# A change to a kernel

A Trainium2 kernel in raw Bass. Each change is traced through the code before it is run; then its result is given, and at the end why.

## The inputs

From the reference program:

~~~python
kernel_name = 'mk_gnn_resnorm_d2_gnn_r32_6052f0'
~~~

The reference program's inputs, by name, type and shape:

~~~text
x: float32 [3125, 128]
src: int32 [103125]
dst: int32 [103125]
edge_attr_20: float32 [103125, 20]
edge_weight: float32 [103125]
L0_gnn_W_in: float32 [128, 128]
L0_gnn_b_in: float32 [128]
L0_gnn_Wf1: float32 [20, 128]
L0_gnn_bf1: float32 [128]
L0_gnn_Wf2: float32 [128, 128]
L0_gnn_bf2: float32 [128]
L0_gnn_Wo1: float32 [128, 128]
L0_gnn_bo1: float32 [128]
L0_gnn_Wo2: float32 [128, 128]
L0_gnn_bo2: float32 [128]
L1_gnn_W1_w: float32 [128, 128]
L1_gnn_W1_b: float32 [128]
L1_gnn_W2_w: float32 [128, 128]
L1_gnn_W2_b: float32 [128]
L1_gnn_Watt_w: float32 [128, 128]
L1_gnn_Watt_b: float32 [128]
L1_gnn_a: float32 [256, 1]
~~~

## The kernel

This version passes the check below. Parts that the changes do not touch are left out, as marked.

~~~python
import math
from contextlib import ExitStack
import concourse.bass as bass
from concourse import mybir
F32 = mybir.dt.float32
BF16 = mybir.dt.bfloat16
I32 = mybir.dt.int32
I16 = mybir.dt.int16
U8 = mybir.dt.uint8
ALU = mybir.AluOpType
ACT = mybir.ActivationFunctionType
AX = mybir.AxisListType.X
P = 128
N, D = 3125, 128
NB = -(-N // P)
NP = NB * P
CB = 5
NC = NB // CB
CN = CB * P
Q = 126
# ... lines 21 to 23 left out
WG = 1024
# ... lines 25 to 40 left out
GP = GB * KT
# ... lines 42 to 44 left out
SC = 7
# ... lines 46 to 53 left out
RW = D + 1
GS = (0, 21, 42, 60, 70, 80, 87, 94, NG)
NS = len(GS) - 1
KS = (8, 8, 7, 4, 4, 3, 3, 3)
LOOPS = [(max(0, (GS[s] * WG * N // E - 16) // P), min(NB, (GS[s + 1] * WG * N // E + 16) // P + 1)) for s in range(NS)]
LOOPS[NS - 1] = (NB - CB, NB)
KF = [[KS[s] + (LOOPS[s][0] <= w < LOOPS[s][1]) for w in range(NB)] for s in range(NS)]
KM = max(KS) + 1
SEG = [g * TG for g in GS]
TS = [SEG[s + 1] - SEG[s] for s in range(NS)]
# ... lines 64 to 66 left out
OBS = [-(-NB // (512 // (RB[b + 1] - RB[b]))) for b in range(NRB)]
R2 = 32 + NB
RMAX = 24
# ... lines 70 to 75 stand in the diff
LAG_END, LEAD_END = 6, 3
LN2 = 0.6931471805599453
EPS = 1e-5
# ... lines 79 to 85 left out
def build(nc, a, out):
    ctx = ExitStack()
    with ctx:
        def sb(name, shape, dt=F32):
            return ctx.enter_context(nc.sbuf_tensor(name, shape, dt))
        def sem(name):
            return ctx.enter_context(nc.semaphore(name))
        def sems(name, n):
            return [sem(f"{name}{k}") for k in range(n)]
        def dram(name, shape, dt=F32):
            return nc.dram_tensor(name, shape, dt).ap()
        table = [dram(f"edge_rows{s}", [(TS[s] + KS[s] + 1) * P, RW]) for s in range(NS)]
# ... lines 98 to 108 left out
        ps_d = ctx.enter_context(nc.psum_tensor("ps_d", [P, 2, 512], F32))
# ... lines 110 to 120 left out
        ones_row = sb("ones_row", [1, 512])
# ... lines 122 to 127 left out
        wo2 = sb("wo2", [P, D])
# ... lines 129 to 139 left out
        c2row = sb("c2row", [1, D])
# ... lines 141 to 147 left out
        last_away = sb("last_away", [P, NB, KS[NS - 1] + 1])
        added = sems("added", XR)
        def scattered(r, halves):
            return 16 * sum(min(TQ, REAL - k * TQ) for k in range(r, halves, XR))
# ... lines 152 to 155 left out
        LK = KS[NS - 1]
        LATE_TILES = NB * LK + CB
        LATE_AT = [w * LK + max(0, w - (NB - CB)) for w in range(NB + 1)]
        LATE_K = [KF[NS - 1][w] for w in range(NB)]
        CHUNK_K = [LATE_K[c * CB] for c in range(NC)]
        assert LATE_AT[NB] == LATE_TILES and all(LATE_K[w] == CHUNK_K[w // CB] for w in range(NB))
        late = yard[:, 0:LATE_TILES * RW].rearrange("p (t d) -> p t d", d=RW)
        late_in = sems("late_in", NC)
        def last_base(eng, w):
# ... lines 165 to 171 stand in the diff
            return edges.enter_context(nc.sbuf_tensor(name, shape, dt))
        win_i = held("win_i", [P, NWIN], I32)
        win_off = held("win_off", [P, NWIN])
        src_col = held("src_col", [P, NT], I32)
        lo_f = held("lo_f", [P, NT])
        pos = held("pos", [P, NT], I32)
        bases = held("bases", [1, NS * NB], I32)
        bases_f = held("bases_f", [1, NS * NB])
        tot_row = held("tot_row", [1, NS * NB])
        tot_all = held("tot_all", [P, NS * NB])
        rounds = held("rounds", [1, 1], I32)
        passes = held("passes", [1, 1], I32)
        slot = held("slot", [P, NS, KM])
        away = held("away", [P, NS, NB, KM])
# ... lines 186 to 202 left out
        def off_slots():
            for s in range(NS):
                k = KS[s] + 1
                ins = nc.vector.tensor_tensor(away[:, s, :, 0:k], slot[:, s, 0:k].unsqueeze(1).to_broadcast([P, NB, k]),
# ... lines 207 to 218 left out
        def plots(first):
            at = [first]
            def plot(shape, dt=F32, size=4):
                rows, count = shape[0], math.prod(shape[1:])
                words = -(-count * size // 4)
                flat = yard[0:rows, at[0]:at[0] + words]
                at[0] += words
                assert at[0] <= YARD
                if dt is not F32:
                    flat = flat.bitcast(dt)[:, 0:count]
                if len(shape) == 2:
                    return flat
                names = "abc"[0:len(shape) - 1]
                return flat.rearrange(f"p ({' '.join(names)}) -> p {' '.join(names)}",
                                      **{n: k for n, k in zip(names, shape[1:])})
            return plot, at
        plot, after = plots(0)
# ... lines 236 to 240 left out
        lo_in = early([NG, WG], I32)
        hi_in = early([NG, WG], I32)
        own = plot([P, NB, P])
# ... lines 244 to 249 stand in the diff
        over = plot([1, RMAX])
        extra_r = plot([1, 1])
        h3_end = plot([P, CB, 3 * D], BF16, 2)
        plot, after = plots(0)
# ... lines 254 to 262 left out
        plot, after = plots(shared)
        dst7 = plot([P, SC, P], I32)
# ... lines 265 to 288 left out
        plot, _ = plots(shared)
        under = plot([P, 2 * SC, NK], BF16, 2).rearrange("p (u c) n -> p u c n", u=2)
        plot, _ = plots(shared + 5 * SC * P)
# ... lines 292 to 295 left out
        plot, after = plots(shared)
# ... lines 297 to 300 left out
        plot, _ = plots(paired)
# ... lines 302 to 305 left out
        f_in = sems("f_in", 2)
        dst_in = sems("dst_in", 2)
        win_in = sems("win_in", 2)
# ... lines 309 to 323 left out
        def own_product(b, k, bank):
            t0, n = span_of(b)
            w0, nw = own_windows(b, k)
            nc.tensor.matmul(bank[:, 0:nw * n], tri_bf[:], win1[:, w0:w0 + nw, t0:t0 + n], start=True, stop=False,
                             skip_group_check=True)
# ... lines 329 to 332 left out
        def own_picked(b, k, bank):
            t0, n = span_of(b)
            w0, nw = own_windows(b, k)
# ... lines 336 to 343 left out
        with ExitStack() as prep:
            def tmp(name, shape, dt=F32):
                return prep.enter_context(nc.sbuf_tensor(name, shape, dt))
# ... lines 347 to 369 left out
            x_in = sem("x_in")
# ... lines 371 to 388 left out
            made = sem("r_made")
# ... lines 390 to 401 left out
            def _(sp):
                sp.dma_start(x_t[:], a["x_t"]).then_inc(x_in, 16)
                sp.dma_start(w_in[:], a["L0_gnn_W_in"]).then_inc(x_in, 16)
                sp.dma_start(b_in_b[:], a["L0_gnn_b_in"].partition_broadcast(P)).then_inc(x_in, 16)
# ... lines 406 to 449 left out
            def _(act):
# ... lines 451 to 459 left out
                def split_cf(k):
                    act.wait_ge(small, 14 + k)
                    left = (cf_row, cf_left, cf_left)[k]
                    nc.scalar.activation(cf_split[:, k, :, :], left[:].unsqueeze(1).to_broadcast([1, TQ, D]),
                                         ACT.Copy).then_inc(cf_ready, 1)
                def high_h(c):
                    act.wait_ge(h_here, c + 1)
                    nc.scalar.activation(h3(c)[:, :, 0:D], h_sum[:, c % 2, :, :],
                                         ACT.Copy).then_inc(h_hi, 1)
                def middle_h(c):
                    act.wait_ge(h_rest, c + 1)
                    nc.scalar.activation(h3(c)[:, :, D:2 * D], h_left[:, c % 2, :, :],
                                         ACT.Copy).then_inc(h_mid, 1)
# ... lines 473 to 487 left out
            def _(pool):
# ... lines 489 to 492 left out
                nc.gpsimd.affine_select(out=ident[:], in_=ident[:], compare_op=ALU.not_equal, fill=1.0, base=0,
                                        pattern=[[-1, P]], channel_multiplier=1).then_inc(pool_made, 1)
                nc.gpsimd.iota(iota_i[:], [[1, P]], base=0, channel_multiplier=0).then_inc(pool_made, 1)
                nc.gpsimd.iota(pcol_i[:], [[1, 1]], base=0, channel_multiplier=1).then_inc(pool_made, 1)
                nc.gpsimd.iota(win_i[:], [[WN, NWIN]], base=0, channel_multiplier=0).then_inc(pool_made, 1)
                nc.gpsimd.memset(tri_bf[:], 1.0).then_inc(made, 1)
                nc.gpsimd.memset(before_w[:, :, :], 1.0).then_inc(made, 1)
                nc.gpsimd.memset(ones_col[:], 1.0).then_inc(made, 1)
                nc.gpsimd.memset(tile_n[:, :, :], 0.0).then_inc(made, 1)
                nc.gpsimd.memset(first_2[:, :], 0.0).then_inc(made, 1)
                nc.gpsimd.memset(sel_w[:, :, :], 0.0).then_inc(made, 1)
# ... lines 504 to 510 stand in the diff
                pool.wait_ge(rk, 3)
                pool.wait_ge(made, 10)
                nc.gpsimd.affine_select(out=sel_w[:, :, :], in_=sel_w[:, :, :], compare_op=ALU.not_equal, fill=256.0,
                                        base=0, pattern=[[1, NB], [0, P]], channel_multiplier=-1).then_inc(made, 1)
                pool.wait_ge(made, 11)
                nc.gpsimd.affine_select(out=sel_w[:, :, :], in_=sel_w[:, :, :], compare_op=ALU.not_equal, fill=1.0,
                                        base=32, pattern=[[1, NB], [0, P]], channel_multiplier=-1).then_inc(made, 1)
                nc.gpsimd.memset(agg_t[:], 0.0).then_inc(agg_zero, 1)
            @block.tensor
            def _(pe):
# ... lines 521 to 528 left out
                pe.wait_ge(x_in, 48)
                h_chunk(0)
                h_chunk(1)
                pe.wait_ge(made, 10)
# ... lines 533 to 580 left out
                pe.wait_ge(made, 12)
# ... lines 582 to 593 left out
            def _(dve):
# ... lines 595 to 604 left out
                def rows_h(c):
# ... lines 606 to 609 left out
                    nc.vector.tensor_tensor(h_sum[:, c % 2, :, :], h_bank(c).rearrange("p (b d) -> p b d", d=D),
                                            b_in_b[:].unsqueeze(1).to_broadcast([P, CB, D]), ALU.add).then_inc(h_here, 1)
# ... lines 612 to 645 left out
                dve.wait_ge(x_in, 48)
# ... lines 647 to 657 left out
                dve.wait_ge(made, 10)
# ... lines 659 to 706 left out
                for s in range(NS):
                    t = slice(SEG[s], SEG[s + 1])
                    ins = nc.vector.scalar_tensor_tensor(first_n[:, t], run_n[:, t], seg_base[:, s:s + 1], tile_nt[:, t],
# ... lines 710 to 717 left out
                dve.wait_ge(made, 10)
# ... lines 719 to 745 left out
        with ExitStack() as conv:
            def tmp(name, shape, dt=F32):
                return conv.enter_context(nc.sbuf_tensor(name, shape, dt))
# ... lines 749 to 755 left out
            pos_now = tmp("pos_now", [P, XR, TQ], I32)
            back = tmp("back", [P, BR, KM, RW])
            back_lo = tmp("back_lo", [P, 4, KM])
            back_one = tmp("back_one", [P, 2, QT_LATE, P])
            wide_one = back_one[:, :, :, :].rearrange("p u k n -> p (u k) n")
# ... lines 761 to 764 left out
            onehot_done = sem("onehot_done")
            win_used = sem("win_used")
            wh_done = sem("wh_done")
# ... lines 768 to 774 stand in the diff
            back_out = sem("back_out")
            g_in = sem("g_in")
# ... lines 777 to 790 left out
            c_out = sems("c_out", 2)
# ... lines 792 to 804 left out
            m_off = sem("m_off")
            m_one = sem("m_one")
# ... lines 807 to 812 stand in the diff
                size = QT_LATE if k >= LATE else QT
                room_left, pieces = size, []
                while room_left and n < len(WINDOWS):
                    s, w = WINDOWS[n]
                    if k < min(2 * GS[s + 1] + (LAG_END if s == NS - 2 else LAG), NH):
                        break
                    if k0 == 0:
                        FIRST_HALF.append(k)
                    t = min(room_left, KF[s][w] - k0)
                    pieces.append((n, s, w, k0, k0 + t, size - room_left))
                    room_left -= t
                    k0 += t
                    if k0 == KF[s][w]:
                        LAST_SET.append(len(SETS))
                        n, k0 = n + 1, 0
                if pieces:
                    SETS.append((k, pieces))
# ... lines 830 to 836 stand in the diff
            iota_pairs = ps_d[:, 1, P:P + (P + KW) // 2]
            iota_lo_ps = iota_pairs.bitcast(BF16)[:, 0:P]
# ... lines 839 to 897 left out
            def one_hots(buf, pair, lo_numbers, key_numbers):
                at = pair if isinstance(pair, slice) else bass.ds(pair, GP)
# ... lines 900 to 909 left out
            def counts(buf):
                for b in range(GB):
                    for k in range(KT):
                        mm = nc.tensor.matmul(count_bank[:, b * KW:(b + 1) * KW], oh_lo[:, buf, b * KT + k, :],
                                              oh_key[:, buf, b * KT + k, :], start=k == 0, stop=k == KT - 1,
                                              skip_group_check=True)
# ... lines 916 to 918 left out
            def base_of(eng, s, w):
                at = w + s * NB
                return value(eng, bases[0:1, bass.ds(at, 1)], TS[s] * P)
            def sources(s, base, k):
                return table[s][bass.ds(base, k * P), :].rearrange("(k p) d -> p k d", p=P)
            block = steps.enter_context(nc.Block())
            @block.sync
            def _(sp):
# ... lines 927 to 933 left out
                    sp.dma_start(h_win[:, i % 2, :], h_rows[window(first, 0), :]).then_inc(win_in[i % 2], 16)
                def load_back(n):
# ... lines 936 to 946 stand in the diff
                    sp.dma_start(src7, a["src7"]).then_inc(e7_in, 16)
                def store_counts(t):
# ... lines 949 to 951 left out
                at = {"loaded": 0, "stored": 0}
                def one_window(groups):
                    loaded, stored = at["loaded"], at["stored"]
# ... lines 955 to 976 left out
                def more_windows():
# ... lines 978 to 984 left out
                    with sp.Fori(0, NG) as i:
                        sp.wait_ge(x_done, i + 1)
                        stand_alone(sp)
                        at = bass.ds(i * WG, WG)
                        sp.dma_start(f_t[0:RBF, 0, :], a["f_t"][:, at]).then_inc(g_in, 16)
                        sp.dma_start(dst_bc[0:3 * WN, 0, :], dst16[at].partition_broadcast(3 * WN)).then_inc(g_in, 16)
# ... lines 991 to 994 left out
                def whole_round(n, segments=NS):
                    for s in range(segments):
                        with sp.Fori(0, NB) as w:
                            base = base_of(sp, s, w)
                            sp.dma_start(back[:, 0, 0:KS[s], :], sources(s, base, KS[s])).then_inc(m_in, 16)
# ... lines 1000 to 1017 left out
                with sp.If(n_win < 2):
# ... lines 1019 to 1022 left out
                    with sp.If(n_round > 1):
                        sp.wait_ge(back_out, len(SETS))
# ... lines 1025 to 1028 left out
                with sp.If(n_pass > 1):
                    with sp.Fori(1, n_pass) as k:
                        sp.wait_ge(l_key, k * len(BANKS))
                        stand_alone(sp)
                        with sp.Fori(0, NB) as t:
                            at = k * NB + t
                            sp.dma_start(stage[:, 0:1, :, :], c_tab[bass.ds(t, 1)].rearrange("a p h n -> p a h n")).then_inc(l_in, 16)
                            sp.wait_ge(l_add, at * TGR + (1 - NB) * TGR)
                            sp.dma_start(c_tab[bass.ds(t, 1)].rearrange("a p h n -> p a h n"),
                                         stage[:, 0:1, :, :]).then_inc(l_out, 16)
                            sp.wait_ge(l_mask, at + 1 - NB)
                            sp.dma_start(m_tab[bass.ds(t, 1)].rearrange("a p h n -> p a h n"),
                                         linked_now[:, 0:1, :, :]).then_inc(l_out, 16)
                            sp.wait_ge(l_out, at * 32 + (1 - NB) * 32)
# ... lines 1043 to 1050 left out
            def _(pe):
# ... lines 1052 to 1056 left out
                def gather(j, bank, rows, first_window):
                    for q in range(TQ):
                        mm = nc.tensor.matmul(ps_wh[:, bank, 1, q * D:(q + 1) * D], onehot_t[:, j, q * P:(q + 1) * P],
                                              rows, start=first_window and q == 0, stop=False,
                                              skip_group_check=True)
# ... lines 1062 to 1089 left out
                    own_product(b, k, ps_d[:, n % 2, :]).then_inc(own_mm, 1)
                def sums(m):
                    pe.wait_ge(back_made, m + 1)
# ... lines 1093 to 1099 stand in the diff
                    if r == 0:
                        pe.wait_ge(r7_made, 7)
                        pe.wait_ge(cs, 2)
# ... lines 1103 to 1105 left out
                    if r == 1:
                        pe.wait_ge(cs, CS_HIGH)
                        for c in range(SC):
                            at = (SC - 1 - c) * P
                            mm = nc.tensor.matmul(ps_d_flat[0:1, at:at + P], low[:, c:c + 1], anti, start=True, stop=True)
                    if r == 2:
                        pe.wait_ge(cs, CS_RUN)
                        for c in range(SC):
                            nc.tensor.matmul(ps_d[:, 0, c:c + 1], high_run[0:1, c * P:(c + 1) * P], ones_row[:, 0:1],
# ... lines 1115 to 1233 left out
            def _(act):
# ... lines 1235 to 1304 left out
                def more_windows():
                    act.wait_ge(lo_made, 2)
                    count_all()
                    with act.Fori(0, NG) as i:
# ... lines 1309 to 1313 left out
                        for j in range(2):
                            weighted_h(j, j, lambda q: bass.ds(i * TG + j * TQ + q, 1)).then_inc(h_copied, 1)
                            put_lo(j, bass.ds(i * TG + j * TQ, TQ)).then_inc(lo_put, 1)
# ... lines 1317 to 1330 left out
            def _(dve):
# ... lines 1332 to 1362 left out
                def compare(out, lo, count, numbers):
                    return nc.vector.tensor_tensor(out, lo.unsqueeze(2).to_broadcast([P, count, P]),
                                                   numbers.unsqueeze(1).to_broadcast([P, count, P]), ALU.is_equal)
# ... lines 1366 to 1373 left out
                def back_ones(m):
                    if m >= 2:
# ... lines 1376 to 1385 stand in the diff
                    ones.then_inc(back_made, 1)
                def rank_part(n):
# ... lines 1388 to 1398 left out
                def table_link(ins):
                    tabled[0] += 1
                    ins.then_inc(rk, 1)
                    dve.wait_ge(rk, tabled[0])
# ... lines 1403 to 1407 left out
                def ranges_part(r):
# ... lines 1409 to 1468 left out
                    if r == 8:
# ... lines 1470 to 1472 left out
                        for b, n in ((0, NK // 2 + 1), (1, NK // 2)):
                            s = b * (NK // 2 + 1)
                            ins = nc.vector.tensor_tensor(spans[:, s:s + n], ps_d[:, b, 0:n], below[:, s:s + n],
# ... lines 1476 to 1500 left out
                def into(m):
                    dve.wait_ge(back_sum, m + 1)
                    if m:
                        dve.wait_ge(back_out, m)
                    rows = [w for n, s, w, k0, k1, o in SETS[m][1]]
                    runs = [c for c in range(len(rows)) if c == 0 or rows[c] == 0] + [len(rows)]
                    for c0, c1 in zip(runs, runs[1:]):
                        o = agg_t[:, rows[c0] * P:(rows[c0] + c1 - c0) * P]
                        ins = nc.vector.tensor_tensor(o, acc(c0, c1 - c0), o, ALU.add)
                    ins.then_inc(back_out, 1)
                def rest_of_tables():
# ... lines 1512 to 1522 stand in the diff
                    table_link(ins)
                    for s in range(NS):
                        w0, w1 = LOOPS[s]
                        ins = nc.vector.tensor_scalar(share[:, s * NB + w0:s * NB + w1], share[:, s * NB + w0:s * NB + w1],
                                                      -1.0 / KS[s], None, ALU.add)
                    table_link(ins)
                    table_link(nc.vector.tensor_reduce(share_top, share, AX, ALU.max))
                    table_link(nc.vector.tensor_scalar(over, round_n, share_top[0:1, 0:1], None, ALU.is_lt))
                    table_link(nc.vector.tensor_reduce(extra_r, over, AX, ALU.add))
                    table_link(nc.vector.tensor_scalar(rounds[:], extra_r, 1.0, None, ALU.add))
# ... lines 1533 to 1570 left out
                def more_windows():
# ... lines 1572 to 1578 left out
                    with dve.Fori(0, NG) as i:
# ... lines 1580 to 1585 left out
                        with dve.Fori(0, n_win) as w:
                            dve.wait_ge(win_used, i * n_win + w + 1)
                            onehot(0, 0, bass.ds(i, 1), bass.ds(w, 1))
                            onehot(1, 0, bass.ds(i, 1), bass.ds(w, 1)).then_inc(onehot_done, 1)
# ... lines 1590 to 1596 left out
                def whole_round(n, segments=NS):
                    for s in range(segments):
                        with dve.Fori(0, NB) as w:
                            dve.wait_ge(m_in, (n + w + s * NB) * 16 + 16)
                            off_window(back_lo[:, 0, 0:KS[s]],
                                       away[:, s, bass.ds(w, 1), 0:KS[s]].rearrange("p a k -> p (a k)"),
                                       back[:, 0, 0:KS[s], D]).then_inc(m_off, 1)
# ... lines 1604 to 1608 left out
                            nc.vector.tensor_tensor(o, acc(0), o, ALU.add).then_inc(m_out, 1)
# ... lines 1610 to 1629 left out
                with dve.If(n_win > 1):
# ... lines 1631 to 1633 left out
                    w0, w1 = LOOPS[NS - 1]
                    past(NS - 1, slice((NS - 1) * NB + w0, (NS - 1) * NB + w1), 1).then_inc(m_past, 1)
# ... lines 1636 to 1638 left out
                with dve.If(n_win < 2):
                    n_round = value(dve, rounds[0:1, 0:1], RMAX + 1, 1)
                    one_window(range(MID, HALVES + 2))
                    dve.wait_ge(back_out, len(SETS))
                    with dve.If(n_round > 1):
                        for s in range(NS):
                            w0, w1 = LOOPS[s]
# ... lines 1646 to 1651 left out
                with dve.If(n_pass > 1):
                    with dve.Fori(1, n_pass) as k:
# ... lines 1654 to 1664 left out
                        with dve.Fori(0, NB) as t:
                            at = k * NB + t
                            dve.wait_ge(l_in, at * 16 + (1 - NB) * 16)
# ... lines 1668 to 1678 left out
            def _(pool):
# ... lines 1680 to 1682 left out
                def range_tables():
# ... lines 1684 to 1687 left out
                    nc.gpsimd.affine_select(out=anti, in_=anti, compare_op=ALU.not_equal, fill=1.0, base=1 - P,
                                            pattern=[[1, P]], channel_multiplier=1).then_inc(r7_made, 1)
                    nc.gpsimd.memset(ones_bf, 1.0).then_inc(r7_made, 1)
                    nc.gpsimd.iota(blk_i, [[1, NK]], base=0, channel_multiplier=0).then_inc(r7_made, 1)
                    nc.gpsimd.iota(tid_i, [[P, SC]], base=0, channel_multiplier=1).then_inc(r7_made, 1)
                    nc.gpsimd.iota(three_i, [[KT, MAXP]], base=KT, channel_multiplier=0).then_inc(r7_made, 1)
                    nc.gpsimd.iota(key_i, [[1, KW]], base=0, channel_multiplier=0).then_inc(r7_made, 1)
# ... lines 1695 to 1734 left out
        x1 = room[:, 0, :].rearrange("p (b d) -> p b d", d=D)
# ... lines 1736 to 1742 left out
        ln_eps = sb("ln_eps", [P, 1])
# ... lines 1744 to 1785 left out
        with ExitStack() as nodes:
            def tmp(name, shape, dt=F32):
                return nodes.enter_context(nc.sbuf_tensor(name, shape, dt))
            bent = gates[:, :].rearrange("p (a k n) -> p a k n", a=5, k=2)
            n_abs = bent[:, 0, :, :]
            n_log = bent[:, 1:3, :, :]
            n_pos = bent[:, 3:5, :, :]
# ... lines 1793 to 1799 stand in the diff
            b1_b = tmp("b1_b", [P, MR])
            s2_lows = tmp("s2_lows", [P, NC])
# ... lines 1802 to 1831 left out
            late_lo = tmp("late_lo", [P, 2, CB, LK + 1])
            late_one = mask_room[:, 0:8 * CB * (LK + 1) * P].bitcast(F32).rearrange("p (u t n) -> p u t n", u=2, n=P)
# ... lines 1834 to 1836 left out
            y = x1[0:Q, :, :]
            x_in = sem("x_node_in")
# ... lines 1839 to 1845 stand in the diff
            late_sum = sem("late_sum")
            late_out = sem("late_out")
            z_mm = sem("z_mm")
            z_sum = sem("z_sum")
            stats_done = sem("stats_done")
            rough = sem("rough")
            refine = sem("refine")
# ... lines 1853 to 1856 left out
            xt_zero = sem("xt_zero")
# ... lines 1858 to 1869 left out
            c_here = sems("c_here", CR)
# ... lines 1871 to 1896 left out
            def part_of(n, c, b):
                return n[:, c % 2, :, :].rearrange("p k n -> p (k n)")[:, b * Q:(b + 1) * Q]
            z_flat = ps_v_flat
            turn_flat = ps_d_flat
            def acc(c):
                return ps_wh[:, 0, :, :].rearrange("p a n -> p (a n)")[:, 0:CB * P]
# ... lines 1903 to 1909 left out
            def _(sp):
# ... lines 1911 to 1918 left out
                def load_counts(n):
# ... lines 1920 to 1925 left out
                    sp.dma_start(c_in[:, n % CR, :, :, :],
                                 c_tab[c * CB:(c + 1) * CB, :, h * HG:(h + 1) * HG, :].rearrange("t p h n -> p t h n")
# ... lines 1928 to 1937 stand in the diff
                                          (masks - 1) * HG <= BESTS[n - CR]):
                        load_mask(masks)
# ... lines 1940 to 1951 left out
            def _(pool):
                pool.wait_ge(ended, 1)
# ... lines 1954 to 1965 stand in the diff
                    refined(pool, mv2, c, stats_done, rough, refine, rstd_done, NC)
            @block.tensor
            def _(pe):
                def sums(c):
# ... lines 1970 to 1972 left out
                    for b in range(CB):
                        for k in range(n):
                            mm = nc.tensor.matmul(acc(c)[:, b * P:(b + 1) * P], late[:, LATE_AT[c * CB + b] + k, 0:D],
                                                  late_one[:, c % 2, b * n + k, :], start=k == 0, stop=k == n - 1,
                                                  skip_group_check=True)
                    mm.then_inc(late_sum, 1)
                def o1(c):
                    pe.wait_ge(late_out, c + 1)
                    if c:
                        pe.wait_ge(soft, 4 * c - 1)
                    for k in range(2):
                        mm = nc.tensor.matmul(o1_banks()[:, k, :], wo1[:],
# ... lines 1985 to 1995 stand in the diff
                def turn(c):
                    pe.wait_ge(x1_done, c + 1)
                    need(pe, xt_done, c)
                    for b in range(CB):
                        mm = nc.tensor.matmul(turn_flat[:, b * P:b * P + Q],
                                              x1[0:Q, c * CB + b, :], ident[0:Q, 0:Q], start=True, stop=True)
# ... lines 2002 to 2011 left out
                def message(c):
                    pe.wait_ge(xt_done, min(c + 2, NC))
                    if c == NC - 1:
                        pe.wait_ge(xt_zero, 2)
                    pe.wait_ge(soft, 4 * NC - 1)
# ... lines 2017 to 2024 left out
                def spread_top(top, ready):
                    pe.wait_ge(gm, ready)
                    nc.tensor.matmul(ps_v[:, 1, 0:1], ones_row[:, 0:P], top, start=True, stop=True).then_inc(hop, 1)
# ... lines 2028 to 2039 left out
                def output(c):
                    pe.wait_ge(mix_done, c * 2 + 1)
                    need(pe, summed, 2 * c)
                    for b in range(CB):
                        nc.tensor.matmul(ps_d_flat[0:Q, b * P:(b + 1) * P], prod[:, b * Q:(b + 1) * Q], w2[:],
                                         start=b % 4 == 0, stop=False, skip_group_check=True)
                    pe.wait_ge(mix_done, c * 2 + 2)
                    for b in range(CB):
# ... lines 2048 to 2054 stand in the diff
                sums(1)
                o1(0)
                sums(2)
# ... lines 2058 to 2085 left out
                for n, (c, h) in enumerate(UNITS):
# ... lines 2087 to 2090 left out
                    for k in range(HG):
                        pe.wait_ge(w_done, n * HG + k + 1)
                        for b in range(CB):
                            mm = nc.tensor.matmul(num(c, b, D + 1), c_in[:, n % CR, b, k, :], msg_sb[:, h * HG + k, 0:D + 1],
                                                  start=h == 0 and k == 0 and b % 3 == 0, stop=h == HB - 1 and k == HG - 1,
                                                  skip_group_check=True)
# ... lines 2097 to 2110 left out
            def _(act):
# ... lines 2112 to 2114 left out
                def keep(c):
                    act.wait_ge(a_used, (c + 1) * HB)
                    nc.scalar.activation(raw[:, c, 0:3, :], sums_of(c, 0), ACT.Copy)
                    nc.scalar.activation(raw[:, c, 3:CB, :], sums_of(c, 1), ACT.Copy).then_inc(raw_done, 1)
# ... lines 2119 to 2125 left out
                def slope(c):
                    act.wait_ge(y_mm, c + 1)
                    need(act, summed, 2 * c)
                    nc.scalar.activation(sloped[:, :, :], ps_d_flat[0:Q, 0:CB * P].rearrange("p (b d) -> p b d", d=D),
                                         ACT.Copy, scale=SLOPE).then_inc(slope_done, 1)
                def softplus(c):
# ... lines 2132 to 2136 left out
                    nc.scalar.activation(n_abs[:, :, :], o1_banks(), ACT.Abs, bias=bo1[:, 0:1]).then_inc(soft, 1)
                    act.wait_ge(soft, n + 1)
                    nc.scalar.activation(n_exp[:, :, :], n_abs[:, :, :], ACT.Exp, scale=-1.0).then_inc(soft, 1)
                    nc.scalar.activation(n_pos[:, c % 2, :, :], o1_banks(), ACT.Relu, bias=bo1[:, 0:1]).then_inc(soft, 1)
                    act.wait_ge(soft, n + 2)
                    nc.scalar.activation(n_log[:, c % 2, :, :], n_exp[:, :, :], ACT.Ln, bias=1.0).then_inc(soft, 1)
# ... lines 2143 to 2148 left out
                def turned_rows(c):
                    act.wait_ge(xt_mm, c + 1)
                    nc.scalar.activation(x1_t[:, c * CQ:(c + 1) * CQ].rearrange("p (b n) -> p b n", n=Q),
                                         slots(turn_flat, P, Q), ACT.Copy).then_inc(xt_done, 1)
                def score_rows(c):
                    act.wait_ge(s2_mm, c + 1)
                    nc.scalar.activation(s2_b[:, c * CQ:(c + 1) * CQ].rearrange("p (k n) -> p k n", k=2), s2_banks(),
                                         ACT.Copy).then_inc(s2_done, 1)
                act.wait_ge(ended, 1)
# ... lines 2158 to 2165 stand in the diff
                softplus(2)
                act.wait_ge(xt_zero, 1)
                inverse_deviation(act, mv, 0, stats_done, rough, 0)
# ... lines 2169 to 2218 left out
            def _(dve):
                def ones(c):
# ... lines 2221 to 2223 left out
                    n, at = CHUNK_K[c], LATE_AT[c * CB]
                    nc.vector.scalar_tensor_tensor(late_lo[:, c % 2, :, 0:n], last_away[:, c * CB:(c + 1) * CB, 0:n], 1000.0,
                                                   late[:, at:at + CB * n, D].rearrange("p (b k) -> p b k", k=n), ALU.mult,
                                                   ALU.add).then_inc(late_ones, 1)
                    dve.wait_ge(late_ones, 2 * c + 1)
                    nc.vector.tensor_tensor(late_one[:, c % 2, 0:CB * n, :].rearrange("p (b k) n -> p b k n", k=n),
                                            late_lo[:, c % 2, :, 0:n].unsqueeze(3).to_broadcast([P, CB, n, P]),
                                            iota_f[:, :].unsqueeze(1).unsqueeze(1).to_broadcast([P, CB, n, P]),
                                            ALU.is_equal).then_inc(late_ones, 1)
                def into(c):
                    dve.wait_ge(late_sum, c + 1)
                    o = agg_t[:, c * CB * P:(c + 1) * CB * P]
# ... lines 2236 to 2242 stand in the diff
                    dve.wait_ge(z_sum, c + 1)
                    stats(dve, x1, st, mv, c, stats_done, 0)
                def lows(c):
# ... lines 2246 to 2248 left out
                def message_rows(c):
                    dve.wait_ge(msg_mm, c + 1)
                    for k, n in ((0, 3), (1, 2)):
                        at = c * CB + 3 * k
                        ins = nc.vector.tensor_tensor(msg_sb[:, at:at + n, :], msg_bank(k).rearrange("p (b d) -> p b d", b=n),
                                                      b1_b[:, :].unsqueeze(1).to_broadcast([P, n, MR]), ALU.add)
# ... lines 2255 to 2338 left out
                def average(c):
                    eps = eps_col[:, c * CB:(c + 1) * CB]
                    need(dve, inv_done, 2 * c)
                    if c < KEPT:
                        dve.wait_ge(raw_done, c + 1)
                        ins = nc.vector.tensor_tensor(denom[:], raw[:, c, :, D], eps, ALU.add)
                    else:
                        dve.wait_ge(a_used, (c + 1) * HB)
                        for k, n in ((0, 3), (1, 2)):
                            ins = nc.vector.tensor_tensor(denom[:, k * 3:k * 3 + n], sums_of(c, k)[:, :, D],
# ... lines 2349 to 2361 left out
                def finish_rows(c):
# ... lines 2363 to 2367 left out
                    nc.vector.tensor_tensor(y[:, c * CB:(c + 1) * CB, :], steep[:, :, :],
                                            x1[0:Q, c * CB:(c + 1) * CB, :], ALU.add).then_inc(summed, 1)
# ... lines 2370 to 2449 left out
~~~

## The check

Each version is built for the chip and then run in the instruction-level simulator with its race detector on. The run must end, and the outputs must be finite and agree with the reference within bounds. A version can fail by a data race, a semaphore race, a deadlock, NaN or inf, wrong values, a read of memory that it has not written, or a refusal by the build. The simulator fills memory that was never written with NaN and refuses most reads of bytes that still belong to an earlier tile.

## Change 1, to the kernel above

~~~diff
--- before.py
+++ after.py
@@ -70,6 +70,8 @@
 NH = NG * 2
 XR = 4
 BR = 8
+BT = 10
+PAIRED = 3
 QT, QT_LATE = 7, 9
 LATE = 2 * NG - 14
 LAG, LEAD = 8, 5
@@ -165,7 +167,7 @@
             return value(eng, last_bases[0:1, w:w + 1], TS[NS - 1] * P)
         def load_late(eng, base, w):
             return eng.dma_start(late[:, LATE_AT[w]:LATE_AT[w] + LATE_K[w], :],
-                                 table[NS - 1][bass.ds(base, LATE_K[w] * P), :].rearrange("(k p) d -> p k d", p=P)
+                                 table[NS - 1][bass.ds(base, LATE_K[w] * P), :].rearrange("(p k) d -> p k d", p=P)
                                  ).then_inc(late_in[w // CB], 16)
         edges = ctx.enter_context(ExitStack())
         def held(name, shape, dt=F32):
@@ -244,6 +246,8 @@
         lo_i = plot([P, NT], I32)
         share = plot([1, NS * NB])
         slot_i = plot([P, KM], I32)
+        late_slot_i = plot([P, 2 * LK + 1], I32)
+        late_slot = plot([P, 2 * LK + 1])
         round_i = plot([1, RMAX], I32)
         round_n = plot([1, RMAX])
         share_top = plot([1, 1])
@@ -504,7 +508,10 @@
                 pool.wait_ge(made, 6)
                 nc.gpsimd.affine_select(out=before_w[:, :, :], in_=before_w[:, :, :], compare_op=ALU.is_gt, fill=0.0,
                                         base=0, pattern=[[0, 2], [1, 32]], channel_multiplier=-1).then_inc(made, 1)
-                nc.gpsimd.iota(slot_i[:], [[P, KM]], base=0, channel_multiplier=1).then_inc(made, 1)
+                nc.gpsimd.iota(slot_i[:], [[P, KM]], base=0, channel_multiplier=1)
+                nc.gpsimd.iota(late_slot_i[:, 0:LK], [[1, LK]], base=0, channel_multiplier=LK)
+                nc.gpsimd.iota(late_slot_i[:, LK:2 * LK + 1], [[1, LK + 1]], base=0,
+                               channel_multiplier=LK + 1).then_inc(made, 1)
                 nc.gpsimd.iota(round_i[:], [[1, RMAX]], base=1, channel_multiplier=0).then_inc(made, 1)
                 nc.gpsimd.affine_select(out=tri_bf[:], in_=tri_bf[:], compare_op=ALU.is_gt, fill=0.0, base=0,
                                         pattern=[[1, P]], channel_multiplier=-1).then_inc(made, 1)
@@ -768,7 +775,7 @@
             h_copied = sem("h_copied")
             lo_put = sem("lo_put")
             x_done = sem("x_done")
-            back_in = sems("back_in", BR)
+            back_in = sems("back_in", BT)
             back_off = sem("back_off")
             back_made = sem("back_made")
             back_sum = sem("back_sum")
@@ -807,6 +814,25 @@
             m_mm = sem("m_mm")
             m_out = sem("m_out")
             WINDOWS = [(s, w) for s in range(NS - 1) for w in range(NB)]
+            RING = BR * KM
+            ring = back[:, :, :, :].rearrange("p r k d -> p (r k) d")
+            SINGLE = PAIRED * NB
+            TOGETHER = [[n] for n in range(SINGLE)] + [list(range(n, min(n + 2, len(WINDOWS))))
+                                                       for n in range(SINGLE, len(WINDOWS), 2)]
+            GROUP = [g for g, together in enumerate(TOGETHER) for n in together]
+            LANDED = [16 * sum(len(TOGETHER[i]) for i in range(g % BT, g + 1, BT)) for g in GROUP]
+            ROOM, BEFORE = [], []
+            for n, (s, w) in enumerate(WINDOWS):
+                at = ROOM[-1][1] if n else 0
+                if at + KF[s][w] > RING:
+                    at = 0
+                ROOM.append((at, at + KF[s][w]))
+                BEFORE.append(max((m for m in range(n) if ROOM[m][0] < ROOM[n][1] and ROOM[n][0] < ROOM[m][1]),
+                                  default=-1))
+                if GROUP[n] >= BT:
+                    BEFORE[n] = max(BEFORE[n], TOGETHER[GROUP[n] - BT][-1])
+            def back_rows(n):
+                return ring[:, ROOM[n][0]:ROOM[n][1], :]
             SETS, LAST_SET, FIRST_HALF = [], [], []
             n = k0 = k = 0
             while n < len(WINDOWS):
@@ -830,7 +856,7 @@
                 k += 1
             SET_AT = {k: m for m, (k, _) in enumerate(SETS)}
             HALVES = k
-            NEEDED = [max(FIRST_HALF[n] - (LEAD_END if WINDOWS[n][0] == NS - 2 else LEAD), SETS[LAST_SET[n - BR]][0] if n >= BR else 0) for n in range(len(WINDOWS))]
+            NEEDED = [max(FIRST_HALF[n] - (LEAD_END if WINDOWS[n][0] == NS - 2 else LEAD), SETS[LAST_SET[BEFORE[n]]][0] if BEFORE[n] >= 0 else 0) for n in range(len(WINDOWS))]
             def acc(first, count=1):
                 return ps_d[:, 0, first * P:(first + count) * P]
             iota_ps = ps_d[:, 1, 0:P]
@@ -936,11 +962,10 @@
                     s, w = WINDOWS[n]
                     if w == 0:
                         all_added(sp, 2 * GS[s + 1])
-                    if n >= BR:
-                        sp.wait_ge(back_sum, LAST_SET[n - BR] + 1)
+                    if BEFORE[n] >= 0:
+                        sp.wait_ge(back_sum, LAST_SET[BEFORE[n]] + 1)
                     base = base_of(sp, s, w)
-                    k = KF[s][w]
-                    sp.dma_start(back[:, n % BR, 0:k, :], sources(s, base, k)).then_inc(back_in[n % BR], 16)
+                    sp.dma_start(back_rows(n), sources(s, base, KF[s][w])).then_inc(back_in[GROUP[n] % BT], 16)
                 def load_edges():
                     sp.wait_ge(pos_put, NRB)
                     sp.dma_start(dst7, a["dst7"]).then_inc(e7_in, 16)
@@ -1093,7 +1118,7 @@
                     need(pe, back_out, m)
                     for c, (n, s, w, k0, k1, o) in enumerate(SETS[m][1]):
                         for t in range(k1 - k0):
-                            mm = nc.tensor.matmul(acc(c), back[:, n % BR, k0 + t, 0:D], back_one[:, m % 2, o + t, :],
+                            mm = nc.tensor.matmul(acc(c), back_rows(n)[:, k0 + t, 0:D], back_one[:, m % 2, o + t, :],
                                                   start=t == 0, stop=t == k1 - k0 - 1, skip_group_check=True)
                     mm.then_inc(back_sum, 1)
                 def ranges_part(r):
@@ -1376,10 +1401,10 @@
                         dve.wait_ge(back_sum, m - 1)
                     for n, s, w, k0, k1, o in SETS[m][1]:
                         if k0 == 0:
-                            dve.wait_ge(back_in[n % BR], (n // BR + 1) * 16)
+                            dve.wait_ge(back_in[GROUP[n] % BT], LANDED[n])
                             k = KF[s][w]
                             off_window(back_lo[:, n % 4, 0:k], away[:, s, w, 0:k],
-                                       back[:, n % BR, 0:k, D]).then_inc(back_off, 1)
+                                       back_rows(n)[:, :, D]).then_inc(back_off, 1)
                             dve.wait_ge(back_off, n + 1)
                         ones = compare(back_one[:, m % 2, o:o + k1 - k0, :], back_lo[:, n % 4, k0:k1], k1 - k0,
                                        iota_ps)
@@ -1512,11 +1537,15 @@
                     tabled[0] = RK_PREP
                     nc.vector.tensor_copy(round_n, round_i)
                     for s in range(NS):
-                        ins = nc.vector.tensor_copy(slot[:, s, :], slot_i)
-                    table_link(ins)
+                        nc.vector.tensor_copy(slot[:, s, :], slot_i)
+                    table_link(nc.vector.tensor_copy(late_slot, late_slot_i))
                     table_link(off_slots())
                     nc.vector.tensor_copy(last_bases[:], bases[:, (NS - 1) * NB:NS * NB])
-                    nc.vector.tensor_copy(last_away[:, :, :], away[:, NS - 1, :, 0:KS[NS - 1] + 1])
+                    for w0, w1, k0, k1 in ((0, NB - CB, 0, LK), (NB - CB, NB, LK, 2 * LK + 1)):
+                        totals = tot_all[:, (NS - 1) * NB + w0:(NS - 1) * NB + w1]
+                        nc.vector.tensor_tensor(last_away[:, w0:w1, 0:k1 - k0],
+                                                late_slot[:, k0:k1].unsqueeze(1).to_broadcast([P, w1 - w0, k1 - k0]),
+                                                totals.unsqueeze(2).to_broadcast([P, w1 - w0, k1 - k0]), ALU.is_ge)
                     for s in range(NS):
                         ins = nc.vector.tensor_scalar(share[:, s * NB:(s + 1) * NB], tot_row[:, s * NB:(s + 1) * NB],
                                                       1.0 / (KS[s] * P), None, ALU.mult)
@@ -1793,7 +1822,6 @@
             mask_room = tmp("mask_room", [P, 2 * NB * HG * Q], U8)
             mask = mask_room[:, :].rearrange("p (u t h n) -> p u t h n", u=2, t=NB, h=HG)
             linked = agg_t[:, 0:QN].bitcast(BF16).rearrange("p (u n) -> p u n", u=2)
-            c2_b = tmp("c2_b", [P, D])
             st = tmp("st", [Q, CB, 6])
             mv = tmp("mv", [Q, NB, 2])
             mv2 = tmp("mv2", [Q, NB, 2])
@@ -1839,7 +1867,6 @@
             mask_in = sems("mask_in", 2)
             c2_mm = sem("c2_mm")
             c2_sb = sem("c2_sb")
-            x_c2 = sem("x_c2")
             o1_mm = sem("o1_mm")
             soft = sem("soft")
             late_ones = sem("late_ones")
@@ -1928,10 +1955,10 @@
                                  ).then_inc(c_here[n % CR], 16)
                 for w in range(CB, 2 * CB):
                     load_late(sp, last_base(sp, w), w)
+                for w in range(3 * CB, NB):
+                    load_late(sp, last_base(sp, w), w)
                 sp.wait_ge(ended, 1)
                 sp.dma_start(x1[0:Q, :, :], a["x_rows"][0:QN, :].rearrange("(b p) d -> p b d", p=Q)).then_inc(x_in, 16)
-                for w in range(3 * CB, NB):
-                    load_late(sp, last_base(sp, w), w)
                 masks = 0
                 for n in range(len(UNITS)):
                     while masks < HB and (masks < 2 and n == masks + 2 or masks >= 2 and n >= CR and
@@ -1954,12 +1981,7 @@
                 all_added(pool, NH)
                 nc.gpsimd.memset(ln_eps[:], EPS).then_inc(xt_zero, 1)
                 nc.gpsimd.memset(x1_t[:, QN:NP], 0.0).then_inc(xt_zero, 1)
-                pool.wait_ge(x_in, 16)
-                pool.wait_ge(c2_sb, 1)
-                for c in range(NC):
-                    xs = x1[0:Q, c * CB:(c + 1) * CB, :]
-                    nc.gpsimd.tensor_tensor(xs, xs, c2_b[0:Q, :].unsqueeze(1).to_broadcast([Q, CB, D]),
-                                            ALU.add).then_inc(x_c2, 1)
+                pool.wait_ge(xt_zero, 1)
                 for c in range(NC):
                     refined(pool, mv, c, stats_done, rough, refine, rstd_done, 0)
                 for c in range(NC):
@@ -1985,11 +2007,14 @@
                                               agg_t[:, c * CQ + k * (CQ // 2):c * CQ + (k + 1) * (CQ // 2)], start=True, stop=True)
                     mm.then_inc(o1_mm, 1)
                 def z(c):
-                    pe.wait_ge(soft, 4 * c + 4)
                     need(pe, z_sum, c)
                     for b in range(CB):
+                        nc.tensor.matmul(z_flat[0:Q, b * P:(b + 1) * P], ones_row[:, 0:Q], c2row[:], start=b % 4 == 0,
+                                         stop=False, skip_group_check=True)
+                    pe.wait_ge(soft, 4 * c + 4)
+                    for b in range(CB):
                         o = z_flat[0:Q, b * P:(b + 1) * P]
-                        nc.tensor.matmul(o, part_of(n_pos, c, b), wo2[:], start=True, stop=False, skip_group_check=True)
+                        nc.tensor.matmul(o, part_of(n_pos, c, b), wo2[:], start=False, stop=False, skip_group_check=True)
                         mm = nc.tensor.matmul(o, part_of(n_log, c, b), wo2[:], start=False, stop=True,
                                               skip_group_check=True)
                     mm.then_inc(z_mm, 1)
@@ -2048,7 +2073,6 @@
                         mm = nc.tensor.matmul(ps_d_flat[0:Q, b * P:(b + 1) * P], total[:, b * Q:(b + 1) * Q], ident[:],
                                               start=False, stop=True, skip_group_check=True)
                     mm.then_inc(y_mm, 1)
-                nc.tensor.matmul(ps_d[:, 1, P:2 * P], ones_row[:, 0:P], c2row[:], start=True, stop=True).then_inc(c2_mm, 1)
                 nc.tensor.matmul(ps_d[:, 1, 2 * P:2 * P + MR], ones_row[:, 0:P], b1x[:], start=True,
                                  stop=True).then_inc(c2_mm, 1)
                 sums(0)
@@ -2158,8 +2182,7 @@
                 all_added(act, NH)
                 for w in range(2 * CB, 3 * CB):
                     load_late(act, last_base(act, w), w)
-                act.wait_ge(c2_mm, 2)
-                nc.scalar.activation(c2_b[:], ps_d[:, 1, P:2 * P], ACT.Copy)
+                act.wait_ge(c2_mm, 1)
                 nc.scalar.activation(b1_b[:], ps_d[:, 1, 2 * P:2 * P + MR], ACT.Copy).then_inc(c2_sb, 1)
                 softplus(0)
                 softplus(1)
@@ -2236,7 +2259,7 @@
                     nc.vector.tensor_tensor(o, acc(c), o, ALU.add).then_inc(late_out, 1)
                 def rows(c):
                     dve.wait_ge(z_mm, c + 1)
-                    dve.wait_ge(x_c2, c + 1)
+                    dve.wait_ge(x_in, 16)
                     xs = x1[0:Q, c * CB:(c + 1) * CB, :]
                     nc.vector.tensor_tensor(xs, z_flat[0:Q, 0:CB * P].rearrange("p (b d) -> p b d", d=D), xs,
                                             ALU.add).then_inc(z_sum, 1)
~~~

### Trace

1. Hunks in order.
 - Constants `BT`, `PAIRED`.
 - `load_late`: DRAM view becomes `(p k)`.
 - Yard plots `late_slot_i`, `late_slot`.
 - Three Pool iotas replace one.
 - `back_in` has 10 semaphores.
 - Ring tables `ROOM`, `BEFORE`, `GROUP`, `LANDED`; `NEEDED`; `load_back`, `sums`, `back_ones` follow them.
 - `last_away` computed from `late_slot` and `tot_all`.
 - `c2_b` and `x_c2` removed; the Pool addition removed; c2 enters by matmul into `z_flat`.
 - SP late loads moved before `ended`; ACT `c2_mm` wait becomes 1; DVE `rows` waits on `x_in`.

2. Late row order. `LK` is 3, with 4 for windows 20 to 24. Partition p, tile k now holds table row base+3p+k. The iota `[[1, LK]]` with `channel_multiplier=LK` gives 3p+k in columns 0:3; the second gives 4p+k in 3:7. The loop tuples (0,20,0,3) and (20,25,3,7) write `last_away[:, 0:20, 0:3]` and `[:, 20:25, 0:4]`. `ones(c)` reads 0:n with `CHUNK_K` = 3,3,3,3,4, so every column read is written. The set of rows is unchanged, and the matmul sum runs over all of them. The old slot comparison in `off_slots` is cut off before its operator; "slot at or past total" fits `is_ge`.

3. Iotas and links. Does `made` change its count? Only the third iota increments, so waits of 10, 11 and 12 keep their meaning. The Trainium skill's GPSIMD page says each Q7 core proceeds through its own share in turn, so the third's completion covers the earlier two. The reader copies after the preparation. `table_link(nc.vector.tensor_copy(late_slot, late_slot_i))` replaces a link on the last slot copy: one increment either way, and DVE waits on it before `off_slots` and `last_away`. Growth is 14 words in the yard; `YARD` itself is left out, so no total can be formed.

4. Ring space. `RING` = 8*9 = 72. Windows 0 to 5 take 9 each (0..54), windows 6 and 7 end at 62 and 70, window 8 would reach 78 and goes to 0..8. It overlaps window 0; window 9 at 8..16 overlaps 0 and 1, so `BEFORE[9]` = 1. `sp.wait_ge(back_sum, LAST_SET[BEFORE[n]] + 1)` closes the reuse, since sums finish in set order. `off_window` reads `back_rows(n)[:, :, D]`, shape [P, KF], equal to k; PE indexes `k0 + t` within the same span.

5. Semaphore totals. There are 175 windows: 75 singles and 50 pairs, 125 groups. Group 0 has `LANDED` 16, group 10 has 32. For window 75 (group 75, index 5) groups 5,15,...,65 are seven singles and group 75 is a pair: 16*9 = 144. Can a later DMA fill an earlier count? Group g+10 waits for the sums of g's last window, which follow DVE's wait on g. Within a pair both members wait for the full total. Closed.

6. Does a pair stall because its second member cannot yet load? Inside a segment the second needs at most the next half, with a lead of 5 (3 in the last segment), and reuse reaches back many windows. Crossing pairs are (99,100) and (149,150). With about 31 nodes per group, tile totals per segment are 206, 207, 180, 104, 104, 78, 78. Segment 2 runs k=128..153, with two tiles of segment 3 at 153. By k=167 segment 3 has 100 tiles; k=168 takes its last four and three of segment 4, whose threshold is 160+8 = 168. So 99 and 100 share a set, and 100 is needed from about 163.

7. The second crossing. Segment 4 has 101 tiles left after 168, 98 go by 182, and k=183 takes three plus four of segment 5. k=184..187 takes 28, then size 9: k=188..191 takes 36, leaving ten, of which k=192 takes nine; window 149 starts there. Window 150 has threshold 194 and `NEEDED` 191. So DVE's wait at half 192 includes a load that SP issues in its step 191, after `all_added(sp, 188)`. Half 187 lies five halves behind the waiting one, and the drain extends two halves past `HALVES`, suggesting its scatter is already produced. Reuse asks only for window 130, at about k=185. The bodies of `one_window` are left out; nothing printed makes SP's step 191 depend on DVE after that wait. The margin is thin, but no cycle is shown.

8. z accumulation. `z_flat` slots are 128 fp32 words: b=0..3 fill bank 0, b=4 starts bank 1. `start=b % 4 == 0` clears each bank once; the PSUM page says the other columns, bits clear, are overwritten. The later products use `start=False` and add. Operands: `ones_row[:, 0:Q]` is [1,126], `c2row` [1,128], output 126 by 128, legal. `need(pe, z_sum, c)` still precedes the first write, so DVE's read of the previous chunk is ordered. The `soft` wait still stands before `n_pos` and `n_log` are read.

9. Waits lost with the Pool block. DVE now waits `x_in` 16 itself before x1. `b1_b` had an order through `c2_sb`; now ACT writes it before `xt_done`, PE's `message` waits on `xt_done`, and DVE waits on `msg_mm`. PE's `turn` overwrites ps_d bank 1 only after `x1_done`, which follows z and `soft`, hence ACT's copy of that bank. `c2_mm` has one producer left and ACT waits for 1. `ln_eps` on Pool is covered by `xt_zero` 1. No printed reader of `c2_b` remains.

10. SP move. Windows 15 to 24 fill late tiles 45..80, words 5805..10320 of yard, before `ended`. Windows 5 to 9 already load before it from the same table, so the table side carries the same order. `yard` is not one of the tensors allocated for the node phase, while x_rows into `room` stays behind `ended`. Whether another plot still lives in those upper words is in left-out lines; no printed late reader conflicts.

11. Weighing. Index arithmetic, semaphore totals and PSUM flags all close. The open risks are the crossing pair at half 192 and the earlier yard loads, neither shown to fail. The riskiest new access is the ring reuse, closed by `sp.wait_ge(back_sum, LAST_SET[BEFORE[n]] + 1)`. The forecast is a pass.

Verdict before the run: it passes the check (chance of passing: 68 in 100).

### Result

The version passed the check. It also gave the right result on a Trainium2 chip.

## Why change 1 passed

A near version failed with a data race:

~~~text
RaceCondition: Single-core race (core 0)
READ(ln_eps) without proper synchronization with prior op WRITE(ln_eps) which is Pool instruction #841, but this READ is only synchronized with Pool instructions through #130.
Prior Instruction I-31206 :  PL Memset wait:S[added3]>=3200 out=[dt.float32@ln_eps_set:[[1, 128], [1, 1]]] mode=Const constant=925353388  update:S[xt_zero]++1
Current Instruction I-31209 :  PL TensorTensor wait:S[stats_done]>=2 out=[dt.float32@ln_var_set:[[25, 126], [1, 5]]] in=[dt.float32@mv_set+1:[[50, 126], [2, 5]], dt.float32@ln_eps_set:[[1, 126], [0, 5]]] op=AluOpType.add  update:S[refine]++1
~~~

From that version to this one:

~~~diff
--- before.py
+++ after.py
@@ -1982,4 +1982,5 @@
                 nc.gpsimd.memset(ln_eps[:], EPS).then_inc(xt_zero, 1)
                 nc.gpsimd.memset(x1_t[:, QN:NP], 0.0).then_inc(xt_zero, 1)
+                pool.wait_ge(xt_zero, 1)
                 for c in range(NC):
                     refined(pool, mv, c, stats_done, rough, refine, rstd_done, 0)
~~~

The change takes out Pool's c2 addition and, with it, an ordering that nothing else supplied. In the passing kernel Pool's `tensor_tensor` instructions, issued after `nc.gpsimd.memset(ln_eps[:], EPS)`, incremented `x_c2`. DVE's `rows` waited on `x_c2`, then gave `z_sum`, then `stats`, then `stats_done`, which the reader in `refined` waits for. So the reader was ordered behind Pool's own memset.

Here `rows` waits on `x_in` instead, so the `stats_done` that chunk 0's read waits for no longer carries any late Pool progress. ACT's `act.wait_ge(xt_zero, 1)` does not order Pool's read.

The line that replaces the chain is `pool.wait_ge(xt_zero, 1)`. The `ln_eps` memset is the first of the two increments, so 1 is enough for it.

The near version differs by that line alone. Its message names the pair: I-31206 writes `ln_eps` and updates `xt_zero`; I-31209 reads it while waiting only on `stats_done>=2`, synchronized with Pool only through #130, not #841.

The deciding rule, from the message, is that Pool program order alone does not order this write and read. What the near version does on a chip was not run; this version gave the right result there.

The trace in hindsight. The forecast was right. Step 9 decided it with "`ln_eps` on Pool is covered by `xt_zero` 1", but it did not say that `x_c2` had carried that order before. Step 11 named ring reuse as the riskiest access; the near version failed at `ln_eps`.

The ring (72 tiles, `BEFORE[9]` = 1), the 144, and the halves 168 and 192 recount, given about 31 nodes per group, which rests on left-out constants.

Steps 7 and 10 rested on left-out `one_window` and yard lines. The simulator run settles the doubt over the crossing pair at half 192 and the earlier late loads, for that schedule.

To carry over. When a block is removed from a Pool queue, list the semaphores it incremented and follow their waiters round to later Pool reads of earlier Pool writes. If the removed increment closed that loop, check that a direct wait on the writer's semaphore, an explicit drain or another chain of waits replaces it.
